# A change to a kernel

A Trainium2 kernel in raw Bass. Each change is traced through the code before it is run; then its result is given, and at the end why.

## The inputs

From the reference program:

~~~python
kernel_name = 'mk_seq_postln_d1_jaxref_r4_d61c99'
~~~

The reference program's inputs, by name, type and shape:

~~~text
L0_attn_x: float32 [8, 1024, 512]
L0_attn_wq: float32 [512, 512]
L0_attn_wk: float32 [512, 512]
L0_attn_wv: float32 [512, 512]
L0_attn_wout: float32 [512, 512]
L0_attn_lambda_q1: float32 [64]
L0_attn_lambda_q2: float32 [64]
L0_attn_lambda_k1: float32 [64]
L0_attn_lambda_k2: float32 [64]
L0_attn_subln_weight: float32 [128]
L0_ffn_gate_w: float32 [64, 512]
L0_ffn_w1: float32 [64, 352, 512]
L0_ffn_w2: float32 [64, 512, 352]
L0_ffn_w3: float32 [64, 352, 512]
L0_ffn_sw1: float32 [704, 512]
L0_ffn_sw2: float32 [512, 704]
L0_ffn_sw3: float32 [704, 512]
~~~

## The kernel

This version passes the check below. Parts that the changes do not touch are left out, as marked.

~~~python
import itertools
from contextlib import ExitStack
import numpy as np
import concourse.bass as bass
from concourse import mybir
F32 = mybir.dt.float32
F32R = mybir.dt.float32r
BF16 = mybir.dt.bfloat16
I32 = mybir.dt.int32
U32 = mybir.dt.uint32
ALU = mybir.AluOpType
ACT = mybir.ActivationFunctionType
AX = mybir.AxisListType
P = 128
BATCH, SEQ, DIM = 8, 1024, 512
TOKENS = BATCH * SEQ
KD = DIM // P
HALF = 64
SUBS = DIM // HALF
HEADS = SUBS // 2
VD = 2 * HALF
FREQ = HALF // 2
GROUP = P // FREQ
LAMBDA_INIT = 0.8 - 0.6 * float(np.exp(-0.3 * 12))
SCALE = 1.0 / (128**-0.5)
EPS = 1e-5
EXPERTS, TOPK, CAP, INTER = 64, 6, 128, 352
SHARED = 704
CHUNK = 512
DMA = 16
FULL = SHARED // P
REST = SHARED - FULL * P
UNITS = FULL + 1
GROUPS = TOKENS // CHUNK
TT = CHUNK // P
HT = -(-INTER // P)
FRONT = 2
assert REST == HALF
class Stage:
    def __init__(self, nc, name):
        self.nc, self.name, self.stack = nc, name, ExitStack()
    def __enter__(self):
        return self
    def __exit__(self, *error):
        return self.stack.__exit__(*error)
    def sbuf(self, name, shape, dt=F32):
        return self.stack.enter_context(self.nc.sbuf_tensor(f"{self.name}_{name}", shape, dt))
    def psum(self, name, shape, dt=F32):
        return self.stack.enter_context(self.nc.psum_tensor(f"{self.name}_{name}", shape, dt))
    def sem(self, name):
        return self.stack.enter_context(self.nc.semaphore(f"{self.name}_{name}"))
def split_product(nc, out, lhs, rhs, first, last):
    nc.tensor.matmul(out, lhs[0], rhs[0], start=first, stop=False)
    nc.tensor.matmul(out, lhs[0], rhs[1], start=False, stop=False)
    return nc.tensor.matmul(out, lhs[1], rhs[0], start=False, stop=last)
class SharedNet:
    def __init__(self, nc, st, x1_parts, total, sw13_t, sw2_t):
        self.nc, self.x1_parts, self.total, self.sw13_t, self.sw2_t = nc, x1_parts, total, sw13_t, sw2_t
        sizes = {"sw13": 4 * KD * SHARED, "x": 2 * KD * CHUNK, "sw2": 2 * UNITS * DIM, "hi": UNITS * CHUNK, "lo": FULL * CHUNK}
        self.room = st.sbuf("room", [P, sum(sizes.values())], F32R)
        at = dict(zip(sizes, itertools.accumulate(sizes.values(), initial=0)))
        part = {name: self.room[:, at[name] : at[name] + size] for name, size in sizes.items()}
        self.sw13 = [part["sw13"][:, i * 2 * KD * SHARED : (i + 1) * 2 * KD * SHARED].rearrange("p (k n) -> p k n", k=KD) for i in range(2)]
        self.sw2 = [part["sw2"][:, i * UNITS * DIM : (i + 1) * UNITS * DIM].rearrange("p (k n) -> p k n", k=UNITS) for i in range(2)]
# ... lines 65 to 73 left out
        self.silu, self.hid = rest[0:2], rest[2:4]
        self.ps_ab = self.z_buf = None
        self.held, self.shared_w13_in, self.shared_w2_in, self.w13_in, self.w2_in = st.sem("held"), st.sem("shared_w13_in"), st.sem("shared_w2_in"), st.sem("w13_in"), st.sem("w2_in")
        self.split_hi, self.split_lo, self.up_done, self.silu_done = st.sem("split_hi"), st.sem("split_lo"), st.sem("up_done"), st.sem("silu_done")
# ... lines 78 to 80 left out
    def load_x(self, sp, g, i, dst):
        sp.dma_start(
            dst.rearrange("p (t w) -> p t w", t=TT).bitcast(F32),
            self.x1_parts[bass.ds(g * TT, TT)].rearrange("t p w -> p t w")).then_inc(self.xt_in[i], DMA)
    def load_weights(self, sp, step):
        if step < 2:
            sp.dma_start(self.w13_raw, self.sw13_t[:, step * SHARED : (step + 1) * SHARED].rearrange("(k p) n -> p k n", p=P)).then_inc(self.shared_w13_in, DMA)
        elif step == 2:
            sp.dma_start(self.w2_raw, self.sw2_t[0 : 3 * P, :].rearrange("(k p) n -> p k n", p=P)).then_inc(self.shared_w2_in, DMA)
        else:
            sp.dma_start(self.w2_raw[:, 0:2, :], self.sw2_t[3 * P : 5 * P, :].rearrange("(k p) n -> p k n", p=P)).then_inc(self.shared_w2_in, DMA)
            for top in (0, REST):
                sp.dma_start(self.w2_raw[top : top + REST, 2, :], self.sw2_t[FULL * P : SHARED, :]).then_inc(self.shared_w2_in, DMA)
    def weights_of(self, i, step):
        if step < 2:
            return self.sw13[i][:, :, step * SHARED : (step + 1) * SHARED]
        return self.sw2[i][:, 3 * (step - 2) : 3 * (step - 2) + 3, :]
    def weights_high(self, act, step):
        if step < 2:
            act.wait_ge(self.shared_w13_in, DMA * (step + 1))
        else:
            act.wait_ge(self.shared_w2_in, DMA * (1, 4)[step - 2])
        self.nc.scalar.copy(self.weights_of(0, step), self.w13_raw if step < 2 else self.w2_raw).then_inc(self.split_hi, 1)
    def weights_low(self, dve, step):
        dve.wait_ge(self.split_hi, step + 1)
        raw = self.w13_raw if step < 2 else self.w2_raw
        self.nc.vector.tensor_tensor(self.weights_of(1, step), raw, self.weights_of(0, step).bitcast(F32), ALU.subtract).then_inc(self.split_lo, 1)
    def up(self, pe, g, u, mark, xt):
        if u >= 2 and mark != ";":
            pe.wait_ge(self.hid_done, UNITS * g + u + 1)
        parts = xt.rearrange("p (t l c w) -> p t l c w", t=TT, l=2, c=KD)
        tiles = [(0, u), (1, FULL + u)] if u < FULL else [(0, 2 * FULL)]
        for ab, tile in tiles[0:1] if mark == ":" else tiles[1:2] if mark == ";" else tiles:
            for c in range(KD):
                cols = slice(tile * P, tile * P + P)
                last = split_product(self.nc, self.ps_ab[u % 2][:, ab, :], (self.sw13[0][:, c, cols], self.sw13[1][:, c, cols]), (parts[:, :, 0, c, :], parts[:, :, 1, c, :]), c == 0, c == KD - 1)
        if mark != ":":
            last.then_inc(self.up_done, 1)
    def down(self, pe, dst, t, mark):
        toks = slice(t * P, t * P + P)
        half = FULL // 2
        for c in range(half) if mark == ":" else range(half, FULL) if mark == ";" else range(FULL):
            split_product(self.nc, dst, (self.hid_hi[:, c, toks], self.hid_lo[:, c, toks]), (self.sw2[0][:, c, :], self.sw2[1][:, c, :]), c == 0, False)
        if mark == ":":
            return
        self.nc.tensor.matmul(dst, self.hid_hi[:, FULL, toks], self.sw2[0][:, FULL, :], start=False, stop=False)
        self.nc.tensor.matmul(dst, self.hid_hi[:, FULL, toks], self.sw2[1][:, FULL, :], start=False, stop=True).then_inc(self.z_done, 1)
    def pe_piece(self, pe, g, piece):
        if piece[0] == "z":
            t = int(piece[1])
            pe.wait_ge(self.hid_lo_done, UNITS * (g + 1))
            pe.wait_ge(self.split_lo, 4)
            self.down(pe, self.ps_ab[t // 2][:, t % 2, :], t, piece[2:])
        else:
            u = int(piece[0])
            if piece == "0:":
                pe.wait_ge(self.split_lo, 2)
                pe.wait_ge(self.xt_in[0], DMA * (g + 1))
                pe.wait_ge(self.z_read, TT * (g + 1))
            self.up(pe, g, u, piece[1:], self.x_t)
    def act_piece(self, act, g, piece):
        if piece[0] != "z" and piece[1:] != ":":
            self.act_unit(act, g, int(piece[0]))
    def act_unit(self, act, g, u):
        n = UNITS * g + u
        w = P if u < FULL else REST
        act.wait_ge(self.up_done, n + 1 + UNITS)
        act.wait_ge(self.hid_done, n + 1)
        self.nc.scalar.activation(self.silu[u % 2][0:w, :], self.ps_ab[u % 2][0:w, 0, :], ACT.Silu).then_inc(self.silu_done, 1)
        act.wait_ge(self.hid_done, n + 3)
        if u == 0:
            act.wait_ge(self.z_done, TT * (g + 1))
        self.nc.scalar.copy(self.hid_hi[0:w, u, :], self.hid[u % 2][0:w, :]).then_inc(self.hid_hi_done, 1)
    def dve_piece(self, dve, g, piece):
        if piece[-1] == ":":
            return
        if piece[0] == "z":
            t = int(piece[1])
            self.z_copy(dve, g, t, self.ps_ab[t // 2][:, t % 2, :])
        else:
            self.dve_hid(dve, g, int(piece[0]))
            self.dve_hid_low(dve, g, int(piece[0]))
    def z_copy(self, dve, g, t, src):
        dve.wait_ge(self.z_done, TT * g + t + 1 + TT)
        dve.wait_ge(self.z_free, TT * g + t + 1)
        self.nc.vector.tensor_copy(self.z_buf[t][:], src).then_inc(self.z_read, 1)
    def dve_hid(self, dve, g, u):
        dve.wait_ge(self.silu_done, UNITS * g + u + 1)
        if u < FULL:
            self.nc.vector.tensor_tensor(self.hid[u % 2], self.ps_ab[u % 2][:, 1, :], self.silu[u % 2], ALU.mult).then_inc(self.hid_done, 1)
        else:
            self.nc.vector.tensor_tensor(self.hid[u % 2][0:REST, :], self.ps_ab[u % 2][REST:P, 0, :], self.silu[u % 2][0:REST, :], ALU.mult).then_inc(self.hid_done, 1)
    def dve_hid_low(self, dve, g, u):
        low, w = (self.hid_lo[:, u, :], P) if u < FULL else (self.hid_hi[REST:P, u, :], REST)
        dve.wait_ge(self.hid_hi_done, UNITS * g + u + 1)
        self.nc.vector.tensor_tensor(low, self.hid[u % 2][0:w, :], self.hid_hi[0:w, u, :].bitcast(F32), ALU.subtract).then_inc(self.hid_lo_done, 1)
    def add_z(self, pool, g, t):
        pool.wait_ge(self.z_read, TT * g + t + 1 + TT)
        pool.sem_inc(self.held, 1)
        self.nc.gpsimd.dma_start(self.total[bass.ds(g * CHUNK + t * P, P), :], self.z_buf[t][:], accum_op=ALU.add).then_inc(self.z_added, DMA)
def project(nc, x_t, w_qk, w_v, rope_plain, rope_cross, q_parts, k_parts, v_parts):
    x_view = x_t.rearrange("(k p) t -> p k t", p=P)
    with Stage(nc, "proj") as st:
# ... lines 184 to 217 left out
        PAIRS = 2 * SUBS // GROUP
        VT = CHUNK // P
        chunks = 2 * BATCH
        with nc.Block() as block:
            @block.sync
            def _(sp):
                sp.dma_start(x_raw[0][:], x_view[:, :, 0:CHUNK]).then_inc(x_in[0], DMA)
                for name in "qvk":
                    raw, source, _ = weights[name]
                    sp.dma_start(raw, source.rearrange("(k p) n -> p k n", p=P)).then_inc(w_in[name], DMA)
                    if name != "q":
                        i = "vk".index(name)
                        sp.dma_start(plain[i][:], rope_plain[i]).then_inc(tables_in[i], DMA)
                        sp.dma_start(cross[i][:], rope_cross[i]).then_inc(tables_in[i], DMA)
# ... lines 232 to 286 left out
            def _(dve):
# ... lines 288 to 290 left out
                nc.vector.tensor_tensor(x_lo[0][:], x_raw[0][:], x_hi[0][:].bitcast(F32), ALU.subtract).then_inc(x_lo_done, 1)
                for n, name in enumerate("qvk"):
                    raw, _, (high, low) = weights[name]
                    dve.wait_ge(w_hi, n + 1)
                    nc.vector.tensor_tensor(low, raw, high.bitcast(F32), ALU.subtract).then_inc(w_lo, 1)
                def qk_low(c, m):
                    dve.wait_ge(hi_done, PAIRS * c + m + 1)
                    nc.vector.tensor_tensor(out_lo[m % 2][:], turned[m % 2][:], out_hi[m % 2][:].bitcast(F32), ALU.subtract).then_inc(lo_done, 1)
                def v_low(c, m):
                    dve.wait_ge(v_hi_done, VT * c + m + 1)
                    nc.vector.tensor_tensor(v_out[m % 2][:, :, 1, :], ps_v[m % 2][:], v_out[m % 2][:, :, 0, :].bitcast(F32), ALU.subtract).then_inc(v_lo_done, 1)
# ... lines 302 to 358 left out
def attend(nc, sh, q_parts, k_parts, v_parts, x, lambdas, subln, w_out, gate_t, ident_in, before_in, empty_slots, x1, x1_parts, total, slots, load_experts):
    TILES = SEQ // P
    QT = 4
    QUADS = 2 * HEADS
    STEPS = QUADS * QT
    DIFF, TURN, LOW, VALUE, BACK, SQUARE, OUT, GATE, ROUTE, HIT, PLACE, SLOT = 1, 2, 3, 6, 9, 10, 24, 28, 30, 31, 32, 36
    VALUE_TILES = [(0, 1, 2, 3), (4, 5, 6), (7,)]
    HALF_TILES = TILES // 2
    LOADS_QK = 8
    BIG = 1.0e6
    with Stage(nc, "att") as st:
        sizes = [2 * CHUNK] * 2 + [2 * SEQ] * 2 + [TILES * 2 * VD, TILES * CHUNK, TILES * CHUNK] * 2
        ends = list(itertools.accumulate(sizes))
        views = [sh.room[:, end - size : end] for end, size in zip(ends, sizes)]
        q_buf = [views[i].rearrange("p (l c) -> p l c", l=2) for i in range(2)]
        k_buf = [views[2 + i].rearrange("p (l c) -> p l c", l=2) for i in range(2)]
# ... lines 375 to 405 left out
        before = st.sbuf("before", [P, P], BF16)
# ... lines 407 to 442 left out
        over = st.sbuf("over", [P, TOPK])
        first_slot = st.sbuf("first_slot", [P, TOPK])
        slot_f = st.sbuf("slot_f", [P, TOPK])
        slot_sum = st.sbuf("slot_sum", [P, TOPK])
        slot = [st.sbuf(f"slot{i}", [P, TOPK], I32) for i in range(QT)]
        entry = [st.sbuf(f"entry{i}", [P, TOPK, 2]) for i in range(QT)]
        ps_s = [st.psum(f"ps_s{s}", [P, SEQ]) for s in range(2)]
        sh.ps_ab = [bank[:].rearrange("p (a c) -> p a c", a=2) for bank in ps_s]
        sh.z_buf = [wo_raw[:, t, :] for t in range(TT)]
        ps_t = st.psum("ps_t", [P, TILES, P])
        ps_o = st.psum("ps_o", [P, CHUNK])
        ps_m = st.psum("ps_m", [P, 512])
        LOGITS, POS = slice(0, EXPERTS), slice(EXPERTS, 2 * EXPERTS)
        weights_in, lam_loaded, consts_in, pads_out = (st.sem(n) for n in ("weights_in", "lam_loaded", "consts_in", "pads_out"))
        held = st.sem("held")
        before_done = st.sem("before_done")
        weight_step = st.sem("weight_step")
        setup_pool, setup_dve, setup_act = st.sem("setup_pool"), st.sem("setup_dve"), st.sem("setup_act")
        qk_in = [st.sem(f"qk_in{i}") for i in range(2)]
        v_in = [st.sem(f"v_in{i}") for i in range(2)]
        s_done = [st.sem(f"s_done{s}") for s in range(2)]
        max_done = [st.sem(f"max_done{s}") for s in range(2)]
        exp_done = [st.sem(f"exp_done{s}") for s in range(2)]
        inv_done, weight_done, diff_done = st.sem("inv_done"), st.sem("weight_done"), st.sem("diff_done")
        t_done, hi_done, lo_done, rest_done, lo2_done = (st.sem(n) for n in ("t_done", "hi_done", "lo_done", "rest_done", "lo2_done"))
        value_done, out_t_done, back_done, raw_done, square_done = (st.sem(n) for n in ("value_done", "out_t_done", "back_done", "raw_done", "square_done"))
        rms_step, normed_done = st.sem("rms_step"), st.sem("normed_done")
        at_done, at_hi_done, at_lo_done = st.sem("at_done"), st.sem("at_hi_done"), st.sem("at_lo_done")
        x_loaded = [st.sem(f"x_loaded{i}") for i in range(2)]
        y_done, sum_done, stats_done, mv_done = (st.sem(n) for n in ("y_done", "sum_done", "stats_done", "mv_done"))
        ln_step, ln_done, x1_done = st.sem("ln_step"), st.sem("ln_done"), st.sem("x1_done")
        x1_stored = [st.sem(f"x1_stored{i}") for i in range(2)]
        parts_stored = st.sem("parts_stored")
        xt_done, xt_hi_done, xt_lo_done = st.sem("xt_done"), st.sem("xt_hi_done"), st.sem("xt_lo_done")
        gate_done, lmax_done, score_done = st.sem("gate_done"), st.sem("lmax_done"), st.sem("score_done")
        route_step, chosen_done, hit_step, mask_done = (st.sem(n) for n in ("route_step", "chosen_done", "hit_step", "mask_done"))
        pos_done, routed_done, seen_done, hit_pos_done, pos_k_done = (st.sem(n) for n in ("pos_done", "routed_done", "seen_done", "hit_pos_done", "pos_k_done"))
        slot_step, slot_done, token_done, entry_free = (st.sem(n) for n in ("slot_step", "slot_done", "token_done", "entry_free"))
        scattered = [st.sem(f"scattered{i}") for i in range(QT)]
        SETUP_POOL, SETUP_DVE = 6, 8
        ROUTE_STEPS, HIT_STEPS, SLOT_STEPS, RMS_STEPS, LN_STEPS = 4, 3, 4, 4, 3
        SCATTER = DMA * TOPK
        TILES_ALL = TOKENS // P
        LOADS = {2: 0, 4: 1, 5: 2, 7: 3}
        SPLITS = {3: 0, 5: 1, 6: 2, 8: 3}
        PIECES = ["0:", "0;", "1:", "1;", "2:", "2;", "3:", "3;", "4:", "4;", "5", None, "z0", "z1", "z2", "z3"]
        FIRST_PIECE = 7
        PIECE_AT = {FIRST_PIECE + len(PIECES) * g + i: (g, piece) for g in range(FRONT) for i, piece in enumerate(PIECES) if piece}
        X_LOADS = {FIRST_PIECE + len(PIECES) * g + PIECES.index("5") + 1: g + 1 for g in range(FRONT)}
        LAST_TURNS = SLOT - QT + 1
        END = FIRST_PIECE + len(PIECES) * FRONT
        def sp_front(sp, jl):
            if jl == 2:
                sp.wait_ge(t_done, BATCH * STEPS)
                sp.wait_ge(value_done, BATCH * QUADS - 1)
                sp.wait_ge(parts_stored, DMA * (TILES_ALL - GATE // QT + 1))
                sh.load_x(sp, 0, 0, sh.x_t)
            if jl in LOADS:
                step = LOADS[jl]
                if step in (1, 3):
                    sp.wait_ge(sh.split_lo, step)
                sh.load_weights(sp, step)
            if jl in X_LOADS:
                sp.wait_ge(sh.up_done, UNITS * (X_LOADS[jl] + 1))
                sh.load_x(sp, X_LOADS[jl], 0, sh.x_t)
        def pe_front(pe, jl):
            if jl in PIECE_AT:
                sh.pe_piece(pe, *PIECE_AT[jl])
        def act_front(act, jl):
            if jl in SPLITS:
                act.wait_ge(s_done[1], BATCH * STEPS)
                act.wait_ge(value_done, BATCH * QUADS - (1 if SPLITS[jl] < 2 else 0))
                sh.weights_high(act, SPLITS[jl])
            if jl - 1 in PIECE_AT:
                sh.act_piece(act, *PIECE_AT[jl - 1])
        def dve_front(dve, jl):
            if jl in SPLITS:
                sh.weights_low(dve, SPLITS[jl])
            if jl - 1 in PIECE_AT:
                sh.dve_piece(dve, *PIECE_AT[jl - 1])
        def pool_front(pool, g):
            for t in range(TT):
                sh.add_z(pool, g, t)
            pool.wait_ge(sh.z_added, DMA * TT * (g + 1))
            pool.sem_inc(sh.z_free, TT)
        def turns(mode):
            return range(SLOT - QT + 1 if mode == "last" else STEPS)
        def live(mode, jl, lag):
            return jl >= lag if mode == "first" else jl < lag if mode == "last" else True
        def quad(b, jl, lag):
            return QUADS * b + (jl - lag) // QT, (jl - lag) // QT % QUADS
        def tile(b, jl, lag):
            at = (jl - lag) // QT
            return TILES * b + at, at % TILES, TILES // 2 * b + at // 2
        def wait_past(eng, sem, value):
            if not isinstance(value, int) or value > 0:
                eng.wait_ge(sem, value)
        def load_qk(sp, b, q):
            th, h, i = q // HEADS, q % HEADS, q % 2
            own = slice(th * CHUNK, th * CHUNK + CHUNK)
            for s in range(2):
                src = slice((2 * h + s) * FREQ, (2 * h + s + 1) * FREQ)
                for ri in range(2):
                    at = s * HALF + ri * FREQ
                    sp.dma_start(q_buf[i][at : at + FREQ].bitcast(F32), q_parts[b, :, ri, src, own].rearrange("l f t -> f l t")).then_inc(qk_in[i], DMA)
                    sp.dma_start(k_buf[i][at : at + FREQ].bitcast(F32), k_parts[b, :, ri, src, :].rearrange("l f t -> f l t")).then_inc(qk_in[i], DMA)
        def load_v(sp, b, q):
            sp.dma_start(v_buf[q % 2][:].bitcast(F32), v_parts[b, q % HEADS].rearrange("(t p) c -> p t c", p=P)).then_inc(v_in[q % 2], DMA)
# ... lines 551 to 582 left out
        def pe_turns(pe, b, mode):
            for jl in turns(mode):
# ... lines 585 to 600 left out
                if live(mode, jl, TURN):
# ... lines 602 to 604 left out
                    for c in range(TILES):
                        if c == HALF_TILES:
                            wait_past(pe, lo2_done, j)
                        last = nc.tensor.matmul(
                            ps_t[:, c, :], diff[jl % 2][:, c * P : c * P + P], ident[:], is_transpose=True,
                            start=c <= HALF_TILES, stop=c < HALF_TILES or c == TILES - 1)
                    last.then_inc(t_done, 1)
                if piece == BACK % QT and live(mode, jl, BACK):
# ... lines 613 to 617 left out
                i = (jl - VALUE) % QT
                if i < len(VALUE_TILES) and live(mode, jl, VALUE):
                    qn, q = quad(b, jl, VALUE)
                    if i == 0:
# ... lines 622 to 626 left out
                    for c in VALUE_TILES[i]:
                        last = split_product(
                            nc, ps_o[:], (v_buf[q % 2][:, c, 0:VD], v_buf[q % 2][:, c, VD:]),
                            (diff_hi[q % 2][:, c, :], diff_lo[q % 2][:, c, :]), c == 0, c == TILES - 1)
                    if i == len(VALUE_TILES) - 1:
                        last.then_inc(value_done, 1)
                if piece == 0 and live(mode, jl, OUT):
# ... lines 634 to 636 left out
        def pe_scores(pe, b, jl):
# ... lines 638 to 643 left out
            for half in range(2):
                cols = slice(half * CHUNK, half * CHUNK + CHUNK)
                for m, (q_part, k_part) in enumerate(((0, 0), (0, 1), (1, 0))):
                    for s in range(2):
                        rows = slice(s * HALF, s * HALF + HALF)
# ... lines 649 to 651 left out
        def pe_turn_heads(pe, b, jl):
            n, _, _ = tile(b, jl, OUT)
            pe.wait_ge(normed_done, n + 1)
            wait_past(pe, routed_done, n)
            for h in range(HEADS):
                last = nc.tensor.transpose(ps_m[:, h * P : h * P + P], normed[:, h, :], ident[:])
            last.then_inc(at_done, 1)
        def pe_product(pe, b, jl):
            n, _, _ = tile(b, jl, OUT)
            pe.wait_ge(weight_step, 3)
            pe.wait_ge(at_lo_done, n + 1)
            for e in range(KD):
                last = split_product(nc, ps_m[:], (heads_t[0][:, e, :], heads_t[1][:, e, :]), (wo[0][:, e, :], wo[1][:, e, :]), e == 0, e == KD - 1)
            last.then_inc(y_done, 1)
        def pe_turn_x1(pe, b, jl):
            n, k, _ = tile(b, jl, OUT)
            pe.wait_ge(sum_done, n + 1)
            pe.wait_ge(x1_done, n + 1)
            for c in range(KD):
                last = nc.tensor.transpose(ps_m[:, c * P : c * P + P], x1_buf[k % 2][:, c * P : c * P + P], ident[:])
            last.then_inc(xt_done, 1)
# ... lines 673 to 745 left out
        def exp(act, b, jl, s):
            j, i = STEPS * b + jl, jl % 2
            act.wait_ge(max_done[s], j + 1)
            wait_past(act, diff_done, j - 1)
            if s == 0:
                q, t = jl // QT, jl % QT
                wait_past(act, normed_done, TILES * (b - 1) + QT * (q // HEADS) + t + 1)
                total = mass0[:, q // HEADS, t, q % HEADS : q % HEADS + 1]
            else:
                total = mass1[:, i : i + 1]
            nc.scalar.activation(prob[s][i][:], ps_s[s][:], ACT.Exp, bias=neg_max[:, s, i : i + 1], accum_out=total).then_inc(exp_done[s], 1)
        def dve_turns(dve, b, mode):
            for jl in turns(mode):
                piece = jl % QT
                n, k, pair = tile(b, jl, OUT)
                if live(mode, jl, LOW):
                    _, q = quad(b, jl, LOW)
                    t = (jl - LOW) % QT
                    own = (slice(None), slice(0, HALF_TILES), slice(t * P, t * P + P))
                    dve.wait_ge(hi_done, STEPS * b + jl - LOW + 1)
                    nc.vector.tensor_tensor(diff_lo[q % 2][own], ps_t[:, 0:HALF_TILES, :], diff_hi[q % 2][own].bitcast(F32), ALU.subtract).then_inc(lo_done, 1)
# ... lines 767 to 796 left out
                if piece == 0 and live(mode, jl, GATE):
                    read_routed(dve, n - 1, live(mode, jl, PLACE))
                    dve.wait_ge(routed_done, n)
                    nc.vector.tensor_reduce(logit_max[:], routed[:, LOGITS], AX.X, ALU.max, negate=True).then_inc(lmax_done, 1)
                elif piece == 0 and live(mode, jl, PLACE):
                    read_last_positions(dve)
# ... lines 803 to 819 left out
        def dve_route(dve, b, jl, place):
            r, k, _ = tile(b, jl, ROUTE)
            done = ROUTE_STEPS * r
            if place == 0:
# ... lines 824 to 826 left out
                dve.sem_inc(held, 1)
                nc.vector.max(top_val[:], score_exp[:]).then_inc(route_step, 1)
            if place == 1:
                dve.wait_ge(route_step, done + 2)
                dve.sem_inc(held, 1)
                nc.vector.max_index(top_idx[:], top_val[:], score_exp[:]).then_inc(route_step, 1)
                dve.wait_ge(entry_free, r + 1)
                nc.vector.tensor_scalar(entry[k % QT][:, :, 1], top_val[:, 0:TOPK], score_inv[:], None, ALU.mult).then_inc(route_step, 1)
        def dve_hit(dve, b, jl):
            r, _, _ = tile(b, jl, HIT)
            dve.wait_ge(route_step, ROUTE_STEPS * r + 3)
            dve.wait_ge(hit_pos_done, r + 1)
            nc.vector.tensor_tensor(
                hit[:], iota[:].unsqueeze(1).to_broadcast([P, TOPK, EXPERTS]),
                top_idx[:, 0:TOPK].unsqueeze(2).to_broadcast([P, TOPK, EXPERTS]), ALU.is_equal).then_inc(hit_step, 1)
        def read_routed(dve, n, placed):
            dve.wait_ge(gate_done, n + 1)
            wait_past(dve, score_done, n)
            if placed:
                dve.wait_ge(pos_done, n)
                nc.vector.tensor_copy(routed[:], ps_m[:, 0 : 2 * EXPERTS]).then_inc(routed_done, 1)
                see_mask(dve)
            else:
                nc.vector.tensor_copy(routed[:, LOGITS], ps_m[:, LOGITS]).then_inc(routed_done, 1)
        def read_last_positions(dve):
            dve.wait_ge(pos_done, TILES_ALL)
            nc.vector.tensor_copy(routed[:, POS], ps_m[:, POS]).then_inc(routed_done, 1)
            see_mask(dve)
        def see_mask(dve):
            nc.vector.tensor_tensor(mask_seen[:], mask_seen[:], mask[:], ALU.add).then_inc(seen_done, 1)
        def row_max(dve, b, jl, s):
            i = jl % 2
            dve.wait_ge(s_done[s], STEPS * b + jl + 1)
            nc.vector.tensor_reduce(neg_max[:, s, i : i + 1], ps_s[s][:], AX.X, ALU.max, negate=True).then_inc(max_done[s], 1)
        def pool_norm(pool, n, par, t, j):
            pool.wait_ge(exp_done[0], j + 1)
# ... lines 863 to 899 left out
        def pool_hit_pos(pool, n):
            pool.wait_ge(routed_done, n + 2)
            pool.wait_ge(hit_step, HIT_STEPS * (n + 1))
            pool.wait_ge(pos_k_done, n + 1)
            nc.gpsimd.tensor_tensor(hit_pos[:], hit[:], routed[:, POS].unsqueeze(1).to_broadcast([P, TOPK, EXPERTS]), ALU.mult).then_inc(hit_pos_done, 1)
        def pool_choose(pool, n, par):
            pool.wait_ge(route_step, ROUTE_STEPS * n + 3)
            pool.sem_inc(held, 1)
            nc.gpsimd.tensor_copy(chosen[par][:], top_idx[:, 0:TOPK]).then_inc(chosen_done, 1)
            pool.wait_ge(hit_step, HIT_STEPS * n + 1)
            nc.gpsimd.tensor_tensor(hit3[:], hit[:, 0 : TOPK // 2, :], hit[:, TOPK // 2 :, :], ALU.add).then_inc(hit_step, 1)
            pool.wait_ge(hit_step, HIT_STEPS * n + 2)
            nc.gpsimd.tensor_tensor(hit2[:], hit3[:, 0, :], hit3[:, 1, :], ALU.add).then_inc(hit_step, 1)
            pool.wait_ge(hit_step, HIT_STEPS * n + 3)
            pool.wait_ge(seen_done, n + 1)
            nc.gpsimd.tensor_tensor(mask[:], hit2[:], hit3[:, 2, :], ALU.add).then_inc(mask_done, 1)
        def pool_scatter(pool, n, at):
# ... lines 917 to 921 left out
            nc.gpsimd.tensor_scalar(over[:], pos_k[:], float(CAP), BIG, ALU.is_ge, ALU.mult).then_inc(slot_step, 1)
            nc.gpsimd.tensor_scalar(first_slot[:], chosen[par][:], float(CAP), None, ALU.mult).then_inc(slot_step, 1)
            nc.gpsimd.tensor_copy(entry[four][:, :, 0], token[:].to_broadcast([P, TOPK])).then_inc(token_done, 1)
            pool.wait_ge(slot_step, done + 2)
            nc.gpsimd.tensor_tensor(slot_f[:], first_slot[:], pos_k[:], ALU.add).then_inc(slot_step, 1)
            pool.wait_ge(token_done, 2 * n + 1)
            pool.sem_inc(held, 1)
            nc.gpsimd.tensor_scalar(token[:], token[:], float(P), None, ALU.add).then_inc(token_done, 1)
            pool.wait_ge(slot_step, done + 3)
            nc.gpsimd.tensor_tensor(slot_sum[:], slot_f[:], over[:], ALU.add).then_inc(slot_step, 1)
# ... lines 932 to 938 left out
            for c in range(TOPK):
                nc.gpsimd.indirect_dma_start(
                    slots, bass.IndirectOffsetOnAxis(ap=slot[four][:, c : c + 1], axis=0), entry[four][:, c, :], None,
                    bounds_check=EXPERTS * CAP - 1, oob_is_err=False,
                ).then_inc(scattered[four], DMA)
        with nc.Block() as block:
            @block.sync
            def _(sp):
# ... lines 947 to 960 left out
                sp_turns(sp, BATCH, "last")
                for jl in range(LAST_TURNS, END + 1):
                    sp_front(sp, jl)
                sp.wait_ge(sh.split_lo, 4)
# ... lines 965 to 973 left out
            def _(pe):
                pe.sem_inc(sh.up_done, UNITS)
                pe.sem_inc(sh.z_done, TT)
                pe.wait_ge(consts_in, 2 * DMA)
                pe.wait_ge(before_done, 2)
                pe.wait_ge(setup_dve, SETUP_DVE)
                pe_turns(pe, 0, "first")
                with pe.Fori(1, BATCH) as b:
                    pe_turns(pe, b, "steady")
                pe_turns(pe, BATCH, "last")
                for jl in range(LAST_TURNS, END + 1):
                    pe_front(pe, jl)
            @block.scalar
            def _(act):
                act.wait_ge(setup_dve, 2)
                nc.scalar.activation(lam_exp[:], lam_sum[:], ACT.Exp).then_inc(setup_act, 1)
                act_turns(act, 0, "first")
                with act.Fori(1, BATCH) as b:
                    act_turns(act, b, "steady")
                act_turns(act, BATCH, "last")
                for jl in range(LAST_TURNS, END + 1):
                    act_front(act, jl)
            @block.vector
            def _(dve):
# ... lines 998 to 1000 left out
                dve.wait_ge(consts_in, 2 * DMA)
                nc.vector.tensor_scalar(neg_ident[:], ident[:], -1.0, None, ALU.mult).then_inc(before_done, 1)
                nc.vector.tensor_copy(before[:], before_f[:]).then_inc(before_done, 1)
                dve.wait_ge(lam_loaded, DMA)
# ... lines 1005 to 1020 left out
                dve_turns(dve, BATCH, "last")
                for jl in range(LAST_TURNS, END + 1):
                    dve_front(dve, jl)
            @block.gpsimd
            def _(pool):
# ... lines 1026 to 1052 left out
                pool_scatter(pool, TILES_ALL - 1, TILES_ALL - 1)
                for g in range(FRONT):
                    pool_front(pool, g)
def load_first(sp, sh, w13_t, e):
    sp.dma_start(sh.w13_raw, w13_t[e].rearrange("(k p) n -> p k n", p=P)).then_inc(sh.w13_in, DMA)
def load_second(sp, sh, w2_t, e):
    last = INTER - (HT - 1) * P
    sp.dma_start(sh.w2_raw[:, 0 : HT - 1, :], w2_t[e, 0 : (HT - 1) * P, :].rearrange("(k p) n -> p k n", p=P)).then_inc(sh.w2_in, DMA)
    sp.dma_start(sh.w2_raw[0:last, HT - 1, :], w2_t[e, (HT - 1) * P : INTER, :]).then_inc(sh.w2_in, DMA)
def experts(nc, sh, x1, slots, w13_t, w2_t, ident_in, total, out):
    SIX, FOUR, MIXED = 6, 4, 10
    PURE = list(range(FRONT + MIXED + 1, GROUPS))
    LAST = INTER - (HT - 1) * P
    FIN = 3
    assert SIX * MIXED + FOUR == EXPERTS
    with Stage(nc, "exp") as st:
# ... lines 1069 to 1119 left out
        fin_out = [st.sem(f"fin_out{i}") for i in range(2)]
        PLAN6 = [["0:", "0;", "1:"], ["1;", "2:", "2;"], ["3:", "3;", "4"], ["5", "z0:", "z0;"], ["z1:", "z1;", "z2:"], ["z2;", "z3:", "z3;"]]
        PLAN4 = [["0:", "0;", "1"], ["2", "3", "4"], ["5", "z0", "z1"], ["z2", "z3:", "z3;"]]
        FINISH = {g: list(range(5 * q, 5 * q + 5)) for q, g in enumerate(PURE)}
        def of_g(g):
            return (SIX * g - SIX * FRONT, SIX // 2 * g - SIX // 2 * FRONT)
        def load_w13(sp, e):
            load_first(sp, sh, w13_t, e)
        def load_w2(sp, e):
            load_second(sp, sh, w2_t, e)
        def w13_high(act, e):
            act.wait_ge(w13_in, DMA * (e + 1))
            nc.scalar.copy(w13[0], w13_raw).then_inc(w13_hi_done, 1)
        def w2_high(act, e):
            act.wait_ge(w2_in, 2 * DMA * (e + 1))
            nc.scalar.copy(w2[0][:, 0 : HT - 1, :], w2_raw[:, 0 : HT - 1, :])
            nc.scalar.copy(w2[0][0:LAST, HT - 1, :], w2_raw[0:LAST, HT - 1, :]).then_inc(w2_hi_done, 1)
        def w13_low(dve, e):
            dve.wait_ge(w13_hi_done, e + 1)
            nc.vector.tensor_tensor(w13[1], w13_raw, w13[0].bitcast(F32), ALU.subtract).then_inc(w13_lo_done, 1)
        def w2_low(dve, e):
            dve.wait_ge(w2_hi_done, e + 1)
            full, rest = (slice(0, P), slice(0, HT - 1)), (slice(0, LAST), HT - 1)
            nc.vector.tensor_tensor(w2[1][full], w2_raw[full], w2[0][full].bitcast(F32), ALU.subtract)
            nc.vector.tensor_tensor(w2[1][rest], w2_raw[rest], w2[0][rest].bitcast(F32), ALU.subtract).then_inc(w2_lo_done, 1)
        def sp_group(sp, g, plan, final):
            for r in range(len(plan)):
                e = of_g(g)[0] + r
                if r == len(plan) - 1:
                    sp.wait_ge(up_done, UNITS * (g + 2))
                    sp.sem_inc(held, 1)
                    sh.load_x(sp, g + 1, 0, x_t[0])
                if not (final and r == len(plan) - 1):
                    sp.wait_ge(w2_lo_done, e + 1)
                    load_w2(sp, e + 1)
                if not (final and r >= len(plan) - 2):
                    sp.wait_ge(w13_lo_done, e + 2)
                    load_w13(sp, e + 2)
        def sp_pure(sp, g):
            q = g - PURE[0]
            if q == 0:
                sp.wait_ge(ey_done, EXPERTS + 1)
            if g + 1 < GROUPS:
                sp.wait_ge(up_done, UNITS * (g + 1))
                sh.load_x(sp, g + 1, (q + 1) % 2, x_t[(q + 1) % 2])
            if q == 0:
                sp.wait_ge(added, DMA * EXPERTS)
            for f in FINISH[g]:
                load_rows(sp, f)
        def load_rows(sp, f):
            if f >= FIN:
                sp.wait_ge(fin_normed, f - FIN + 1)
            sp.wait_ge(z_added, DMA * TT * (f + 1))
            sp.dma_start(fin[f % FIN], total[f * CHUNK : (f + 1) * CHUNK, :].rearrange("(p t) d -> p t d", t=TT)).then_inc(fin_in[f % FIN], DMA)
        def pe_group(pe, g, plan):
            for r in range(len(plan)):
                e, i, pair = of_g(g)[0] + r, r % 2, of_g(g)[1] + r // 2
                pe.wait_ge(gathered[i], DMA * (pair + 1))
# ... lines 1178 to 1207 left out
        def pe_pure(pe, g):
            q = g - PURE[0]
            pe.wait_ge(xt_in[q % 2], DMA * (q // 2 + 1 if q % 2 else PURE[0] + q // 2 + 1))
            for u in range(UNITS):
                if q == 0 and u < 2:
                    pe.wait_ge(z_read, TT * (g + 1))
                elif u < 2:
                    pe.wait_ge(hid_done, UNITS * g + u + 1)
                sh.up(pe, g, u, "", x_t[q % 2])
                if u == 0 and q:
                    pe_down(pe, g - 1)
        def pe_down(pe, g):
            pe.wait_ge(hid_lo_done, UNITS * (g + 1))
            if g == PURE[0]:
                pe.wait_ge(ye_done, EXPERTS + 1)
            for t in range(TT):
                if g > PURE[0]:
                    pe.wait_ge(z_read, TT * g + t + 1)
                sh.down(pe, z_banks[t][:], t, "")
        def act_group(act, g, plan, final):
            for r in range(len(plan)):
                e, i = of_g(g)[0] + r, r % 2
                act.wait_ge(xet_done, e + 2)
# ... lines 1231 to 1235 left out
                nc.scalar.activation(e_silu[:], ps_a[:, 0:INTER], ACT.Silu).then_inc(esilu_done, 1)
                if not (final and r == len(plan) - 1):
                    w13_high(act, e + 1)
                sh.act_piece(act, g, plan[r][1])
# ... lines 1240 to 1248 left out
        def act_pure(act, g):
            q = g - PURE[0]
            for u in range(UNITS):
                sh.act_unit(act, g, u)
                if u == 0 and q:
                    act_finish(act, FINISH[g - 1][4])
                if u >= 2:
                    act_finish(act, FINISH[g][u - 2])
        def act_finish(act, f):
            i = f % FIN
            act.wait_ge(fin_ready, f + 1)
            if f >= 2:
                act.wait_ge(fin_out[f % 2], DMA * (f // 2))
            for t in range(TT):
                last = nc.scalar.activation(done[f % 2][:, t, :], fin[i][:, t, :], ACT.Identity, bias=shift[i][:, t : t + 1], scale=rstd[i][:, t : t + 1])
            last.then_inc(fin_normed, 1)
            act.wait_ge(fin_normed, f + 1)
            act.dma_start(out[f * CHUNK : (f + 1) * CHUNK, :].rearrange("(p t) d -> p t d", t=TT), done[f % 2]).then_inc(fin_out[f % 2], DMA)
        def dve_group(dve, g, plan, final):
            for r in range(len(plan)):
                e, i = of_g(g)[0] + r, r % 2
                dve.wait_ge(xet_hi_done, e + 1)
# ... lines 1271 to 1279 left out
                nc.vector.tensor_tensor(e_hid_t[1][0:LAST, HT - 1, :], ps_et[0:LAST, (HT - 1) * P : HT * P], e_hid_t[0][0:LAST, HT - 1, :].bitcast(F32), ALU.subtract).then_inc(eht_copied, 1)
                if not (final and r == len(plan) - 1):
                    w13_low(dve, e + 1)
                sh.dve_piece(dve, g, plan[r][2])
        def dve_pure(dve, g):
            q = g - PURE[0]
            for u in range(UNITS):
                sh.dve_hid(dve, g, u)
                if u == 0 and q:
                    dve_down(dve, g - 1)
                sh.dve_hid_low(dve, g, u)
                if u:
                    dve_finish(dve, FINISH[g][u - 1])
        def dve_down(dve, g):
            for t in range(TT):
                sh.z_copy(dve, g, t, z_banks[t][:])
        def dve_finish(dve, f):
            i = f % FIN
            dve.wait_ge(fin_in[i], DMA * (f // FIN + 1))
            for t in range(TT):
                last = nc.vector.bn_stats(fin_stats[i][:, t, :], fin[i][:, t, :])
            last.then_inc(fin_stats_done, 1)
            dve.wait_ge(fin_stats_done, f + 1)
            if f >= FIN:
                dve.wait_ge(fin_ready, f - FIN + 1)
            for t in range(TT):
                last = nc.vector.bn_aggr(mean_var[i][:, t, :], fin_stats[i][:, t, :])
            last.then_inc(fin_mv_done, 1)
        def pick(pool, e, r):
            i = r % 2
            nc.gpsimd.tensor_copy(rows[r][:], row_of[:, bass.ds(e, 1)]).then_inc(row_picked, 1)
            nc.gpsimd.tensor_copy(gates[i][:], gate_of[:, bass.ds(e, 1)]).then_inc(gate_picked, 1)
            pool.wait_ge(row_picked, e + 1)
            pool.wait_ge(xet_done, e)
            pool.sem_inc(held, 1)
            nc.gpsimd.indirect_dma_start(
                xe[i][:], None, x1, bass.IndirectOffsetOnAxis(ap=rows[r][:, 0:1], axis=0),
                bounds_check=TOKENS + CAP - 1, oob_is_err=False,
            ).then_inc(gathered[i], DMA)
        def z_tiles(pieces):
            return [int(p[1]) for p in pieces if p[0] == "z" and p[-1] != ":"]
        def pool_after(pool, g, r, plan):
            pool.wait_ge(added, DMA * (of_g(g)[0] + r + 1))
            pool.sem_inc(ye_free, 1)
            for t in z_tiles(plan[r]):
                sh.add_z(pool, g, t)
        def pool_z_free(pool, g, r, plan):
            tiles = z_tiles(plan[r])
            if tiles:
                pool.wait_ge(z_added, DMA * (TT * g + tiles[-1] + 1))
                pool.sem_inc(z_free, len(tiles))
        def pool_group(pool, g, plan, first, final):
            for r in range(len(plan)):
                e, i = of_g(g)[0] + r, r % 2
                before = (g, r - 1, plan) if r else (g - 1, SIX - 1, PLAN6)
                if not (final and r == len(plan) - 1):
                    pick(pool, e + 1, (r + 1) % len(plan))
                if not (first and r == 0):
                    pool_after(pool, *before)
# ... lines 1339 to 1341 left out
                nc.gpsimd.indirect_dma_start(
                    total, bass.IndirectOffsetOnAxis(ap=rows[r][:, 0:1], axis=0), ye[i][:], None,
                    bounds_check=TOKENS + CAP - 1, compute_op=ALU.add,
                ).then_inc(added, DMA)
            if final:
                pool_after(pool, g, len(plan) - 1, plan)
                pool_z_free(pool, g, len(plan) - 1, plan)
        def pool_pure(pool, g):
            if g > PURE[0]:
                pool_down(pool, g - 1)
            for f in FINISH[g]:
                pool_finish(pool, f)
        def pool_down(pool, g):
            for t in range(TT):
                sh.add_z(pool, g, t)
                pool.wait_ge(z_added, DMA * (TT * g + t + 1))
                pool.sem_inc(z_free, 1)
        def pool_finish(pool, f):
            i = f % FIN
            pool.wait_ge(fin_mv_done, f + 1)
            if f >= FIN:
                pool.wait_ge(fin_normed, f - FIN + 1)
            nc.gpsimd.tensor_tensor(var_eps[i][:], mean_var[i][:, :, 1], eps_col[:], ALU.add).then_inc(fin_step, 1)
            nc.gpsimd.tensor_tensor(neg_mean[i][:], zeros[:], mean_var[i][:, :, 0], ALU.subtract).then_inc(fin_step, 1)
            pool.wait_ge(fin_step, 3 * f + 2)
            nc.gpsimd.tensor_tensor(rstd[i][:], var_eps[i][:], pow_col[:], ALU.pow).then_inc(fin_step, 1)
            pool.wait_ge(fin_step, 3 * f + 3)
            nc.gpsimd.tensor_tensor(shift[i][:], neg_mean[i][:], rstd[i][:], ALU.mult).then_inc(fin_ready, 1)
        with nc.Block() as block:
            @block.sync
            def _(sp):
# ... lines 1373 to 1375 left out
                load_w13(sp, 1)
                with sp.Fori(FRONT, FRONT + MIXED) as g:
                    sp_group(sp, g, PLAN6, False)
                sp_group(sp, FRONT + MIXED, PLAN4, True)
                for g in PURE:
                    sp_pure(sp, g)
# ... lines 1382 to 1386 left out
            def _(pe):
# ... lines 1388 to 1393 left out
                for w in range(2):
                    nc.tensor.transpose(ps_y[:, w * EXPERTS : (w + 1) * EXPERTS], table[:, :, w], ident[0:EXPERTS, 0:EXPERTS]).then_inc(table_t, 1)
                with pe.Fori(FRONT, FRONT + MIXED) as g:
                    pe_group(pe, g, PLAN6)
                pe_group(pe, FRONT + MIXED, PLAN4)
                for g in PURE:
                    pe_pure(pe, g)
                pe_down(pe, GROUPS - 1)
            @block.scalar
            def _(act):
                act.sem_inc(ye_done, 1)
                w13_high(act, 0)
                with act.Fori(FRONT, FRONT + MIXED) as g:
                    act_group(act, g, PLAN6, False)
                act_group(act, FRONT + MIXED, PLAN4, True)
                for g in PURE:
                    act_pure(act, g)
                act_finish(act, FINISH[PURE[-1]][4])
                act_finish(act, GROUPS - 1)
            @block.vector
            def _(dve):
# ... lines 1415 to 1419 left out
                w13_low(dve, 0)
                with dve.Fori(FRONT, FRONT + MIXED) as g:
                    dve_group(dve, g, PLAN6, False)
                dve_group(dve, FRONT + MIXED, PLAN4, True)
                for g in PURE:
                    dve_pure(dve, g)
# ... lines 1426 to 1428 left out
            def _(pool):
# ... lines 1430 to 1437 left out
                nc.gpsimd.indirect_dma_start(
                    xe[0][:], None, x1, bass.IndirectOffsetOnAxis(ap=rows[0][:, 0:1], axis=0),
                    bounds_check=TOKENS + CAP - 1, oob_is_err=False,
                ).then_inc(gathered[0], DMA)
                pool_group(pool, FRONT, PLAN6, True, False)
                with pool.Fori(FRONT + 1, FRONT + MIXED) as g:
                    pool_group(pool, g, PLAN6, False, False)
                pool_group(pool, FRONT + MIXED, PLAN4, False, True)
                pool.wait_ge(fin_const, 3)
                for g in PURE:
# ... lines 1448 to 1450 left out
def layer(nc, x, x_t, w_qk, w_v, w_out, lambdas, subln, gate_t, w13_t, w2_t, sw13_t, sw2_t, rope, ident, before, empty_slots, out):
    q_parts = nc.dram_tensor("q_parts", (BATCH, 2, 2, SUBS * FREQ, SEQ), F32).ap()
    k_parts = nc.dram_tensor("k_parts", (BATCH, 2, 2, SUBS * FREQ, SEQ), F32).ap()
    v_parts = nc.dram_tensor("v_parts", (BATCH, HEADS, SEQ, 2 * VD), F32).ap()
    x1 = nc.dram_tensor("x1", (TOKENS + CAP, DIM), F32).ap()
    x1_parts = nc.dram_tensor("x1_parts", (TOKENS // P, P, 2 * DIM), F32).ap()
    total = nc.dram_tensor("total", (TOKENS + CAP, DIM), F32).ap()
    slots = nc.dram_tensor("slots", (EXPERTS * CAP, 2), F32).ap()
    project(nc, x_t, w_qk, w_v, (rope[0], rope[2]), (rope[1], rope[3]), q_parts, k_parts, v_parts)
    def load_experts(sp):
        load_first(sp, sh, w13_t, 0)
        load_second(sp, sh, w2_t, 0)
# ... lines 1463 to 1466 left out
def shape_constants():
    inv = 1.0 / 10000.0 ** (np.arange(0, HALF, 2)[: HALF // 2].astype(np.float64) / HALF)
    angle = np.outer(np.arange(SEQ), inv)
    cos = np.tile(np.cos(angle).astype(np.float32).T, (GROUP, 1))
    sin = np.tile(np.sin(angle).astype(np.float32).T, (GROUP, 1))
    plain, cross = np.stack([cos, sin], 1), np.stack([-sin, cos], 1)
    rope = np.stack([plain * np.float32(SCALE), cross * np.float32(SCALE), plain, cross])
    ident = np.eye(P, dtype=np.float32)
    before = np.triu(np.ones((P, P), np.float32), 1)
    empty = np.zeros((EXPERTS * CAP, 2), np.float32)
    empty[:, 0] = TOKENS + np.tile(np.arange(CAP), EXPERTS)
    return {"rope": np.ascontiguousarray(rope), "ident": ident, "before": before, "empty_slots": empty}
def by_rotation(w):
    w = w.reshape(SUBS // GROUP, GROUP, FREQ, 2, DIM)
    return w.transpose(0, 3, 1, 2, 4).reshape(DIM, DIM).T
def kernel(**inputs):
    import concourse.bacc as bacc
    from concourse.bass_utils import run_bass_kernel_spmd
    a = {name.removeprefix("L0_"): np.asarray(value) for name, value in inputs.items()}
    x = a["attn_x"].reshape(TOKENS, DIM)
    sw1, sw3 = a["ffn_sw1"], a["ffn_sw3"]
    full = SHARED // P * P
    arrays = {
# ... lines 1490 to 1494 left out
        "lambdas": np.stack([a[f"attn_lambda_{n}"] for n in ("q1", "q2", "k1", "k2")]),
        "subln": a["attn_subln_weight"][:, None],
        "gate_t": a["ffn_gate_w"].T,
        "w13_t": np.concatenate([a["ffn_w1"].transpose(0, 2, 1), a["ffn_w3"].transpose(0, 2, 1)], 2),
# ... lines 1499 to 1505 left out
    for name, value in arrays.items():
        arrays[name] = value = np.ascontiguousarray(value)
        args[name] = nc.dram_tensor(f"in_{name}", value.shape, mybir.dt.from_np(value.dtype), kind="ExternalInput").ap()
    out = nc.dram_tensor("out", (TOKENS, DIM), F32, kind="ExternalOutput").ap()
# ... lines 1510 to 1513 left out
~~~

## The check

Each version is built for the chip and then run in the instruction-level simulator with its race detector on. The run must end, and the outputs must be finite and agree with the reference within bounds. A version can fail by a data race, a semaphore race, a deadlock, NaN or inf, wrong values, a read of memory that it has not written, or a refusal by the build. The simulator fills memory that was never written with NaN and refuses most reads of bytes that still belong to an earlier tile.

## Change 1, to the kernel above

~~~diff
--- before.py
+++ after.py
@@ -133,7 +133,7 @@
             self.down(pe, self.ps_ab[t // 2][:, t % 2, :], t, piece[2:])
         else:
             u = int(piece[0])
-            if piece == "0:":
+            if piece in ("0", "0:"):
                 pe.wait_ge(self.split_lo, 2)
                 pe.wait_ge(self.xt_in[0], DMA * (g + 1))
                 pe.wait_ge(self.z_read, TT * (g + 1))
@@ -485,12 +485,13 @@
         TILES_ALL = TOKENS // P
         LOADS = {2: 0, 4: 1, 5: 2, 7: 3}
         SPLITS = {3: 0, 5: 1, 6: 2, 8: 3}
-        PIECES = ["0:", "0;", "1:", "1;", "2:", "2;", "3:", "3;", "4:", "4;", "5", None, "z0", "z1", "z2", "z3"]
-        FIRST_PIECE = 7
-        PIECE_AT = {FIRST_PIECE + len(PIECES) * g + i: (g, piece) for g in range(FRONT) for i, piece in enumerate(PIECES) if piece}
-        X_LOADS = {FIRST_PIECE + len(PIECES) * g + PIECES.index("5") + 1: g + 1 for g in range(FRONT)}
         LAST_TURNS = SLOT - QT + 1
-        END = FIRST_PIECE + len(PIECES) * FRONT
+        PIECES = [(g, piece) for g in range(FRONT) for piece in ["0", "1", "2", "3", "4", "5", "z0", "z1", "z2", "z3"]]
+        FIRST_PIECE = 9
+        OPEN = [jl for jl in range(FIRST_PIECE, LAST_TURNS + len(PIECES)) if jl % QT in (1, 2) or jl >= LAST_TURNS]
+        PIECE_AT = dict(zip(OPEN, PIECES))
+        X_LOADS = {jl + 1: g + 1 for jl, (g, piece) in PIECE_AT.items() if piece == "5"}
+        END = max(PIECE_AT) + 1
         def sp_front(sp, jl):
             if jl == 2:
                 sp.wait_ge(t_done, BATCH * STEPS)
~~~

### Trace

1. The hunks, in order.
 - `pe_piece`: the three opening waits (`split_lo`, `xt_in[0]`, `z_read`) now also apply to the piece named `"0"`.
 - Tables in `attend`: `PIECES` becomes a list of 20 pairs (g, piece), with whole units instead of halves. `FIRST_PIECE` goes from 7 to 9. `OPEN` chooses the turns, and `PIECE_AT`, `X_LOADS` and `END` follow from it. Touched: `ps_ab[0..1]` (four PSUM banks), `x_t`, `hid`, `silu`, `hid_hi`, `hid_lo`, `z_buf`, and the semaphores `split_lo`, `up_done`, `silu_done`, `hid_done`, `hid_hi_done`, `hid_lo_done`, `z_done`, `z_read`, `z_free`, `xt_in[0]`. No shape and no allocation changes.

2. The tables by hand. `LAST_TURNS = 36 - 4 + 1 = 33`, and it is defined before `OPEN` uses it. `OPEN` spans 9 to 52. Below 33 it keeps 9, 10, 13, 14, 17, 18, 21, 22, 25, 26, 29, 30, which is 12 turns. From 33 every turn is kept, so 20 pieces end at 40.
 - g=0: units 0..5 at 9, 10, 13, 14, 17, 18; z0..z3 at 21, 22, 25, 26.
 - g=1: units 0, 1 at 29, 30; units 2..5 at 33..36; z0..z3 at 37..40.
 - `X_LOADS = {19: 1, 37: 2}`, `END = 41`.

 The `zip` drops no piece. The tail loops run 33..41, so ACT and DVE, which lag one turn, reach the piece at 40 in turn 41.

3. Does each name parse? For `"0"`, `piece[1:]` is empty, so `up` takes both tiles and `last.then_inc(self.up_done, 1)` runs once. `act_piece` tests `piece[1:] != ":"`, which holds. `dve_piece` tests `piece[-1] == ":"`, which does not. For `"z0"`, `piece[2:]` is empty, as before. Each unit therefore gives one `up_done`, one `silu_done`, one `hid_done`, one `hid_hi_done` and one `hid_lo_done`, the same totals as with halves.

4. Are the opening waits lost for whole pieces? With the old test, `"0"` would have skipped them. The first hunk admits it, so (0,"0") waits for `split_lo` 2, `xt_in[0]` 16 and `z_read` 4, and (1,"0") for `split_lo` 2, `xt_in[0]` 32 and `z_read` 8. `PLAN6` and `PLAN4` contain `"0:"` and no `"0"`, so the expert stage keeps its waits.

5. PSUM reuse inside a group. `up` waits on `hid_done` for `UNITS * g + u + 1` when `u >= 2` and the mark is not `";"`. An empty mark qualifies. ACT's `n + 1` and `n + 3` show an initial credit of 2; its increment lies in left-out lines. For u=2, g=0 the wait is 3, which is unit 0 finished by DVE. That multiply follows `silu_done`, so both readers of `ps_ab[0]` are done. For g=1, u=5 it is 12, meaning unit index 9, the previous user of `ps_ab[1]`. While ACT reads unit 0 in the first pair of banks, PE fills unit 1 in the other pair, so no bank is shared.

6. Between units and z. z0 and z1 reuse `ps_ab[0]` (last held unit 4), and z2 and z3 reuse `ps_ab[1]` (unit 5). PE waits for `hid_lo_done` 6 or 12, which follows both readers of every unit. Each z tile has its own bank, so DVE copying z0 beside PE writing z1 is free of a collision. At (1,"0") `z_read` 8 is the credit 4 plus all four copies. Unit 1 has no wait of its own, but it comes later on PE than that wait. Closed.

7. Is the hidden state overwritten while `down` reads it? `act_unit` with u=0, g=1 waits for `z_done` 8, where PE's credit is `sem_inc(sh.z_done, TT)`, so all of group 0's down products are finished before `hid_hi` is rewritten. `hid_lo` follows through `hid_hi_done`.

8. `x_t`. At turn 19 SP waits for `up_done` 12: PE's credit 6 plus six units, the last at turn 18. At turn 37 it waits for 18, reached by (1,"5") at 36. Both loads follow the last read, and (1,"0") at 29 waits for the turn-19 load. The first load at turn 2 is unchanged, as are the waits that release the attention buffers under it.

9. Could removing the `None` slot lock the tail? At 37 PE wants `hid_lo_done` 12, which DVE produces at 37 from the piece at 36. ACT and DVE in turn 37 need `up_done` 18, already issued by PE at 36. SP in 37 needs the same value. None needs PE's z0, so there is no cycle. The other units wait backwards: unit 2 at 13 on DVE turn 10, unit 3 at 14 on turn 11, unit 4 at 17 on turn 14, z0 at 21 on turn 19, and (1,"0") at 29 on turn 27.

10. `z_free` is the suspicious one, because Pool raises it only in `pool_front`, after `pool_scatter(pool, TILES_ALL - 1, ...)`. Group 0 copies need 1..4 and must come from an initial credit in left-out lines, unchanged. Group 1's z0 copy needs 5. It sits at DVE turn 38, formerly 36. All attention turns of DVE end at 32, so everything the last scatter could need from DVE is already issued. `pool_front(0)` needs only `z_read` up to 8, produced at DVE turn 27. Closed.

11. Could SP stalled at 19 hold something PE needs by 18? The old load at 18 waited for PE turn 17; the new pair has the same one-turn distance. The bodies of `sp_turns` and `act_turns`, and parts of `pe_turns` and `dve_turns`, are left out, so exact placement within a turn cannot be confirmed. A later SP turn waiting on an earlier PE turn is the safe direction.

12. Weights and the start. `SPLITS` ends at 8 and pieces now begin at 9. PE still waits for `split_lo` 2 before units and 4 before z. `weights_high` keeps its `s_done` and `value_done` waits. The accumulation flags are unchanged: the two tiles of a unit lie in separate banks, each starting at `c == 0`. The Trainium skill's PSUM page says a first matmul clears the written-bits of its own 2 KiB bank only, so doing both tiles in one piece disturbs nothing.

13. Weighing. No increment count changes, every moved piece keeps its wait, and every dependency points to an earlier or equal turn with no cycle. The riskiest access is (1,"0") overwriting `ps_ab[0]` and reading the reloaded `x_t`. It is closed by `if piece in ("0", "0:"):` with its three waits. The residual risk is the left-out turn bodies. The forecast is a pass.

Verdict before the run: it passes the check (chance of passing: 92 in 100).

### Result

The version passed the check. It also gave the right result on a Trainium2 chip.

## Why change 1 passed

A near version failed with a data race:

~~~text
PsumBankConflict: PSUM bank conflict (core 0): PE WRITE(att_ps_s1) and the earlier DVE READ(att_ps_s1) both use PSUM bank 3, partitions 0-31, and nothing orders them: the earlier instruction is DVE instruction #2800 and engine PE is only synchronized with DVE instructions through #2799.
Prior Instruction I-8390 : DVE TensorCopy wait:S[sh_z_free]>=4 out=[dt.float32@att_wo_raw_set+1536:[[2048, 128], [1, 512]]] in=[dt.float32@att_ps_s1_set+512:[[1024, 128], [1, 512]]]  update:S[sh_z_read]++1
[cut]
~~~

From that version to this one:

~~~diff
--- before.py
+++ after.py
@@ -134,5 +134,5 @@
         else:
             u = int(piece[0])
-            if piece == "0:":
+            if piece in ("0", "0:"):
                 pe.wait_ge(self.split_lo, 2)
                 pe.wait_ge(self.xt_in[0], DMA * (g + 1))
~~~

The weakest place is the start of group 1. Piece `(1, "0")` writes `ps_ab[0]`, and unit 1 then writes `ps_ab[1]` with no wait of its own, since `up` waits on `hid_done` only for `u >= 2`. The z tiles of group 0 were in these banks, and DVE copies them out. Whole pieces are named `"0"`, so `if piece in ("0", "0:"):` is what brings in `pe.wait_ge(self.z_read, TT * (g + 1))`: 8 for group 1, the credit of 4 plus four copies.

The near version kept `if piece == "0:":`, which no piece in the new table matches. Its message names DVE I-8390: wait `sh_z_free` >= 4, output `att_wo_raw_set+1536`, input `att_ps_s1_set+512`. That is the copy of z3 in group 0, out of `ps_ab[1][:, 1, :]`, bank 3. The PE writer is not named as a piece; it is likely unit 1 of group 1, whose second tile goes there. PE was ordered only through #2799, one short of #2800.

The deciding rule is that two engines on one PSUM bank and quadrant need an order. The check enforces it, as the message shows, and the Trainium skill's PSUM page calls such overlap a hardware error. The same line restores the `xt_in[0]` and `split_lo` waits; their loss alone was not run.

The trace in hindsight. The forecast was right, and steps 4 and 6 decided it: the first hunk gives `"0"` its three waits, `z_read` reaches 8, and unit 1 comes later on PE. Step 12 is false in one place: "`weights_high` keeps its `s_done` and `value_done` waits". Those waits stand in `act_front`; `weights_high` waits on `shared_w13_in` or `shared_w2_in`. Steps 5, 6 and 10 took the credits of `hid_done`, `z_read` and `z_free` from left-out lines, and step 11 left the placement inside a turn open. The pass settles these for this build, and the chip run gave the right result.

To carry over. When pieces of work are renamed or merged in a schedule table, check every string test that attaches waits to a piece name, and check that the first writers of each reused PSUM bank still come after the wait for its last reader.
